# A change to a kernel

A Trainium2 kernel in Tile for eight cores. Each change is traced through the code before it is run; then its result is given, and at the end why.

## The inputs

From the reference program:

~~~python
kernel_name = 'mk_hybrid_d1_jaxref_r8_7be352'
~~~

The reference program's inputs, by name, type and shape, before any split over the cores:

~~~text
L0_attn_a_x: bfloat16 [2, 512, 256]
L0_attn_a_qkv: bfloat16 [256, 768]
L0_attn_a_o_proj: bfloat16 [256, 256]
L0_attn_a_gamma: bfloat16 [256]
L0_attn_a_beta: bfloat16 [256]
L0_attn_b_D_param: bfloat16 [256]
L0_attn_b_log_dt: bfloat16 [256]
L0_attn_b_A_real_log: bfloat16 [256, 8]
L0_attn_b_A_imag: bfloat16 [256, 8]
L0_attn_b_C_re: bfloat16 [256, 8]
L0_attn_b_C_im: bfloat16 [256, 8]
L0_ffn_gate_w: bfloat16 [256, 768]
L0_ffn_up_w: bfloat16 [256, 768]
L0_ffn_down_w: bfloat16 [768, 256]
L0_ffn_gate_scale: bfloat16 [768]
L0_ffn_up_scale: bfloat16 [768]
L0_ffn_down_scale: bfloat16 [256]
~~~

## The kernel

This version passes the check below.

~~~python
import math
import concourse.bass as bass
from concourse import mybir
from concourse.libnrt import PhysicalAddress, get_dma_mask_from_physical, logical_to_physical_core_id
F32 = mybir.dt.float32
BF16 = mybir.dt.bfloat16
U16 = mybir.dt.uint16
ALU = mybir.AluOpType
ACTF = mybir.ActivationFunctionType
ENG = mybir.EngineType
EPS = 1e-5
ALL8 = ("core_a", "core_b", "hbm")
def input_shard_spec():
    return {
        "L0_ffn_gate_w": (None, ALL8),
        "L0_ffn_up_w": (None, ALL8),
        "L0_ffn_down_w": (None, ALL8),
        "L0_ffn_gate_scale": (ALL8,),
        "L0_ffn_up_scale": (ALL8,),
        "L0_ffn_down_scale": (ALL8,),
    }
def kernel(tc, ins, outs):
    nc = tc.nc
    x = ins["L0_attn_a_x"]
    out = outs[0]
    V, S, G, T = nc.vector, nc.scalar, nc.gpsimd, nc.tensor
    groups = [list(range(8))]
    MAGIC = 1.5 * 2.0 ** 20
    with (
        nc.allow_non_contiguous_dma(reason="small parameter vectors"),
        nc.allow_low_precision(reason="bf16 operands"),
        tc.tile_pool(name="sb", bufs=1) as sb,
        tc.tile_pool(name="ps", bufs=1, space=bass.MemoryType.PSUM) as psp,
    ):
        def ps(bank, shape, dt=F32, name="pst"):
            return psp.tile(shape, dt, tag=f"b{bank}", name=name)
        def t_(shape, dt, name):
            return sb.tile(shape, dt, name=name)
        wall = t_([128, 8, 576], BF16, "wall")
        kall = t_([128, 8, 256], BF16, "kall")
        vall = t_([128, 8, 256], BF16, "vall")
        gat = t_([128, 8, 256], BF16, "gat")
        xo = t_([128, 256], BF16, "xo")
        mask = t_([128, 512], BF16, "mask")
        dmy = t_([128, 512], BF16, "dmy")
        pdm = psp.tile([128, 512], F32, tag="spin", name="pdm")
        X = psp.tile([128, 256], F32, tag="X", name="X")
        def spin(n, w=512):
            for _ in range(n):
                T.matmul(pdm[:, 0:w], dmy[:, 0:128], dmy[:, 0:w], start=True, stop=True)
        with (
            tc.collective(replica_groups=groups, shared_outs=[wall[:], kall[:], vall[:], gat[:]], sems=6) as cc,
            tc.manual_schedule(engines={ENG.PE, ENG.DVE, ENG.Activation, ENG.Pool, ENG.SP}),
        ):
            S.preload_act_table_set("natural_log_exp_and_others")
            xrows = x.rearrange("b s h -> (b s) h").rearrange("(p r) h -> p r h", r=8)
            for arm in tc.SwitchCoreId([ENG.SP], n=256):
                nc.sync.dma_start(out=xo[:], in_=xrows[:, arm.logical % 8, :])
            wqk = t_([128, 2, 512], BF16, "wqk")
            wv_ = t_([128, 2, 256], BF16, "wv_")
            gb = t_([128, 4], BF16, "gb")
            wraw = t_([128, 576], BF16, "wraw")
            wsc = t_([128, 576], BF16, "wsc")
            wrow = t_([1, 224], BF16, "wrow")
            wo = t_([128, 2, 256], BF16, "wo")
            s4in = t_([128, 4, 2, 8], BF16, "s4in")
            s4v = t_([128, 2, 2], BF16, "s4v")
            qkv = ins["L0_attn_a_qkv"]
            def s4load(e, i, nm):
                e.dma_start(out=s4in[:, i], in_=ins[f"L0_attn_b_{nm}"][:, :].rearrange("(c p) n -> p c n", p=128))
            def s4vec(e, i, nm):
                e.dma_start(out=s4v[:, i], in_=ins[f"L0_attn_b_{nm}"][:].rearrange("(c p) -> p c", p=128))
            nc.scalar.dma_start(out=gb[:, 0:2], in_=ins["L0_attn_a_gamma"][:].rearrange("(c p) -> p c", p=128))
            nc.sync.dma_start(out=wqk[:], in_=qkv[:, 0:512].rearrange("(c p) n -> p c n", p=128))
            nc.scalar.dma_start(out=gb[:, 2:4], in_=ins["L0_attn_a_beta"][:].rearrange("(c p) -> p c", p=128))
            for i, nm in enumerate(("gate", "up")):
                nc.sync.dma_start(out=wraw[:, 192 * i:192 * i + 192].rearrange("p (c i) -> p c i", c=2),
                                  in_=ins[f"L0_ffn_{nm}_w"][:, :].rearrange("(c p) i -> p c i", p=128))
            nc.scalar.dma_start(out=wv_[:], in_=qkv[:, 512:768].rearrange("(c p) n -> p c n", p=128))
            nc.sync.dma_start(out=wraw[:, 384:576].rearrange("p (k o) -> p k o", k=6),
                              in_=ins["L0_ffn_down_w"][:, :].rearrange("(p k) o -> p k o", k=6))
            for nm, o, n in (("gate", 0, 96), ("up", 96, 96), ("down", 192, 32)):
                nc.sync.dma_start(out=wrow[0:1, o:o + n], in_=ins[f"L0_ffn_{nm}_scale"][:].unsqueeze(0))
            nc.sync.dma_start(out=wo[:], in_=ins["L0_attn_a_o_proj"][:, :].rearrange("(c p) n -> p c n", p=128))
            s4load(nc.sync, 0, "A_real_log")
            s4load(nc.sync, 2, "C_re")
            s4load(nc.sync, 3, "C_im")
            s4vec(nc.sync, 1, "D_param")
            V.memset(dmy[:], 0.0)
            spin(7)
            ident2 = t_([128, 256], BF16, "ident2")
            ident = ident2[:, 0:128]
            gbf = t_([128, 4], F32, "gbf")
            ones = t_([128, 128], BF16, "ones")
            G.memset(ident2[:], 1.0)
            G.affine_select(out=ident, in_=ident, pattern=[[-1, 128]], compare_op=ALU.is_equal,
                            fill=0.0, base=0, channel_multiplier=1)
            V.memset(mask[:], 0.0)
            s4vec(G, 0, "log_dt")
            s4load(G, 1, "A_imag")
            for arm in tc.SwitchCoreId([ENG.Pool], n=256):
                for b in range(2):
                    mk = mask[64 * b:64 * b + 64, :].rearrange("p (k r j) -> p k r j", k=4, r=8)
                    G.affine_select(out=mk, in_=mk, pattern=[[-128, 4], [-1, 8], [-8, 16]], compare_op=ALU.is_ge,
                                    fill=-1e36, base=arm.logical % 8, channel_multiplier=8)
            upad = t_([128, 2, 2, 128], BF16, "upad")
            V.memset(upad[:], 0.0)
            V.memset(ones[:], 1.0)
            mhalf = t_([128, 1], F32, "mhalf")
            V.memset(mhalf[:], -0.5)
            epsc = t_([128, 2], F32, "epsc")
            V.memset(epsc[:, 0:1], EPS)
            V.memset(epsc[:, 1:2], EPS * EPS)
            sts = t_([128, 3, 9], F32, "sts")
            V.memset(sts[:], 0.0)
            V.memset(sts[:, :, 8:9], 256 * EPS)
            st = t_([128, 6], F32, "st")
            V.bn_stats(out=st[:], in_=xo[:])
            mv = t_([128, 2], F32, "mv")
            V.bn_aggr(out=mv[:], in_=st[:])
            rr = t_([128, 2], F32, "rr")
            lr = t_([128, 2], F32, "lr")
            S.activation(lr[:, 1:2], mv[:, 1:2], ACTF.Ln, scale=1.0 + EPS, bias=epsc[:, 1:2])
            S.activation(rr[:, 1:2], lr[:, 1:2], ACTF.Exp, scale=-0.5)
            S.activation(lr[:, 0:1], mv[:, 1:2], ACTF.Ln, bias=epsc[:, 0:1])
            S.activation(rr[:, 0:1], lr[:, 0:1], ACTF.Exp, scale=-0.5)
            xc = t_([128, 256], BF16, "xc")
            V.tensor_scalar(out=xc[:], in0=xo[:], scalar1=mv[:, 0:1], scalar2=None, op0=ALU.subtract)
            dr = t_([128, 128], BF16, "dr")
            V.tensor_scalar(out=dr[:], in0=ident, scalar1=rr[:, 1:2], scalar2=None, op0=ALU.mult)
            V.tensor_copy(out=gbf[:, 0:2], in_=gb[:, 0:2])
            V.tensor_copy(out=gbf[:, 2:4], in_=gb[:, 2:4])
            nown = t_([128, 256], BF16, "nown")
            V.tensor_scalar(out=nown[:], in0=xo[:], scalar1=mv[:, 0:1], scalar2=rr[:, 1:2],
                            op0=ALU.subtract, op1=ALU.mult)
            pn = [ps(1 + hc, [128, 8, 16], F32, f"pn{hc}") for hc in range(2)]
            for hc in range(2):
                T.matmul(pn[hc][:], xc[:, 128 * hc:128 * hc + 128], dr[:], start=True, stop=True)
            pkT = ps(0, [128, 2, 256], BF16, "pkT")
            for kc in range(2):
                for c in range(2):
                    T.transpose(pkT[:, kc, 128 * c:128 * c + 128], wqk[:, c, 256 + 128 * kc:384 + 128 * kc], ident)
            spin(1)
            xnT = t_([128, 256], BF16, "xnT")
            xnv = xnT[:].rearrange("p (j q) -> p q j", q=16)
            V.tensor_scalar(out=xnv[:, 0:8], in0=pn[0][:], scalar1=gbf[:, 0:1],
                            scalar2=gbf[:, 2:3], op0=ALU.mult, op1=ALU.add)
            S.activation(xnv[:, 8:16], pn[1][:], ACTF.Identity, scale=gbf[:, 1:2], bias=gbf[:, 3:4])
            dt_ = t_([128, 2], F32, "dt_")
            AA = t_([128, 2, 2, 8], F32, "AA")
            inc_k = cc.remote_dma_broadcast_einops(kall[:], xnT[:], remote_sem=cc.sems[0], repeat="R p f -> S p R f")
            inc_v = cc.remote_dma_broadcast_einops(vall[:], nown[:], remote_sem=cc.sems[1],
                                                   repeat="R (c j) f -> S (R j) c f", sizes={"j": 16})
            wkT = t_([128, 2, 256], BF16, "wkT")
            S.copy(wkT[:], pkT[:])
            pq = [ps(3 + kc, [128, 128], F32, f"pq{kc}") for kc in range(2)]
            for kc in range(2):
                for hc in range(2):
                    T.matmul(pq[kc][:], wqk[:, hc, 128 * kc:128 * kc + 128], xnv[:, 8 * hc:8 * hc + 8],
                             start=hc == 0, stop=hc == 1)
            wE = t_([128, 576], BF16, "wE")
            wt = t_([128, 576], F32, "wt")
            wq = t_([128, 576], BF16, "wq")
            wp = t_([128, 16, 36], BF16, "wp")
            V.tensor_scalar(out=wE[:].bitcast(U16), in0=wraw[:].bitcast(U16), scalar1=0x7F80, scalar2=None,
                            op0=ALU.bitwise_and)
            V.tensor_scalar(out=wE[:], in0=wE[:], scalar1=2.0 ** -6, scalar2=MAGIC, op0=ALU.max, op1=ALU.mult)
            qT = t_([128, 2, 128], BF16, "qT")
            V.tensor_scalar(out=qT[:, 0, :], in0=pq[0][:], scalar1=1.0 / 16, scalar2=None, op0=ALU.mult)
            S.mul(qT[:, 1, :], pq[1][:], 1.0 / 16)
            S.activation(dt_[:], s4v[:, 0], ACTF.Exp)
            S.activation(AA[:, 0], s4in[:, 0], ACTF.Exp)
            _n = [0]
            def t16(w=1):
                _n[0] += 1
                return sb.tile([128, w, 2, 8] if w > 1 else [128, 2, 8], F32, name=f"s4t{_n[0]}")
            def tt(a, b_, op, o=None, w=1):
                o = t16(w)[:] if o is None else o
                G.tensor_tensor(out=o, in0=a, in1=b_, op=op)
                return o
            def ts(a, s1, op0, s2=None, op1=None):
                o = t16()
                kw_ = {} if op1 is None else {"op1": op1}
                G.tensor_scalar(out=o[:], in0=a, scalar1=s1, scalar2=s2, op0=op0, **kw_)
                return o[:]
            def two(a):
                return a.unsqueeze(1).to_broadcast([128, 2, 2, 8])
            dtb = dt_[:].unsqueeze(2).to_broadcast([128, 2, 8])
            G.tensor_copy(out=AA[:, 1], in_=s4in[:, 1])
            dim = tt(AA[:, 1], dtb, ALU.mult)
            big = 1.5 * 2.0 ** 23
            c1 = float(int(2 * math.pi * 256)) / 256
            c2 = 2 * math.pi - c1
            kk = ts(dim, 1.0 / (2 * math.pi), ALU.mult, big, ALU.add)
            kk = ts(kk, big, ALU.subtract)
            red = tt(dim, ts(kk, c1, ALU.mult), ALU.subtract)
            dre = tt(AA[:, 0], dtb, ALU.mult)
            red = tt(red, ts(kk, c2, ALU.mult), ALU.subtract)
            pi_lo = 3.1415925
            red = ts(red, pi_lo, ALU.min, -pi_lo, ALU.max)
            sq = tt(AA[:], AA[:], ALU.mult, w=2)
            den = tt(sq[:, 0], sq[:, 1], ALU.add)
            pu = [ps(1 + c, [128, 128], F32, f"pu{c}") for c in range(2)]
            for c in range(2):
                for kc in range(2):
                    T.matmul(pu[c][:], wkT[:, kc, 128 * c:128 * c + 128], qT[:, kc, :], start=kc == 0, stop=kc == 1)
            udst = [upad[:, c, :, :].rearrange("p b (e j) -> p (b e) j", e=2)[:, 0:4:3, :] for c in range(2)]
            V.tensor_copy(out=udst[0], in_=pu[0][:].rearrange("p (b j) -> p b j", b=2))
            S.copy(udst[1], pu[1][:].rearrange("p (b j) -> p b j", b=2))
            V.tensor_tensor(out=wt[:], in0=wraw[:], in1=wE[:], op=ALU.add)
            V.tensor_tensor(out=wq[:], in0=wt[:], in1=wE[:], op=ALU.subtract)
            pvT = ps(0, [128, 2, 256], BF16, "pvT")
            for kc in range(2):
                for c in range(2):
                    T.transpose(pvT[:, kc, 128 * c:128 * c + 128], wv_[:, c, 128 * kc:128 * kc + 128], ident)
            pws = ps(5, [128, 224], F32, "pws")
            T.matmul(pws[:], ones[0:1, :], wrow[:], start=True, stop=True)
            psc = [ps(3 + th, [128, 256], F32, f"psc{th}") for th in range(2)]
            for th in range(2):
                T.matmul(psc[th][:], ident, mask[:, 256 * th:256 * th + 256], start=True, stop=False)
            psT = [ps(1 + b, [128, 4, 64], F32, f"psT{b}") for b in range(2)]
            for b in range(2):
                for k in range(4):
                    T.matmul(psT[b][:, k, :], mask[:, 128 * k:128 * k + 128], ident[:, 64 * b:64 * b + 64],
                             start=k == 0, stop=False, skip_group_check=True)
            wvT = t_([128, 2, 256], BF16, "wvT")
            S.copy(wvT[:], pvT[:])
            S.copy(wsc[:, 0:384].rearrange("p (w c i) -> p w c i", w=2, c=2),
                   pws[:, 0:192].rearrange("p (w i) -> p w i", w=2).unsqueeze(2).to_broadcast([128, 2, 2, 96]))
            S.copy(wsc[:, 384:576].rearrange("p (k e) -> p k e", k=6),
                   pws[:, 192:224].unsqueeze(1).to_broadcast([128, 6, 32]))
            gu, dn = slice(0, 384), slice(384, 576)
            V.tensor_tensor(out=wp[:, :, 0:24].rearrange("p i (c k) -> p c i k", c=4),
                            in0=wq[:, gu].rearrange("p (c i k) -> p c i k", c=4, i=16),
                            in1=wsc[:, gu].rearrange("p (c i k) -> p c i k", c=4, i=16), op=ALU.mult)
            V.tensor_tensor(out=wp[:, :, 24:36].rearrange("p i (k e) -> p k i e", e=2),
                            in0=wq[:, dn].rearrange("p (k i e) -> p k i e", i=16, e=2),
                            in1=wsc[:, dn].rearrange("p (k i e) -> p k i e", i=16, e=2), op=ALU.mult)
            inc_w = cc.remote_dma_broadcast_einops(wall[:], wp[:].rearrange("p i q -> p (i q)"),
                                                   remote_sem=cc.sems[2], repeat="R p f -> S p R f")
            rs = t_([128, 2], F32, "rs")
            V.tensor_scalar(out=rs[:, 0:1], in0=rr[:, 0:1], scalar1=1.0, scalar2=None, op0=ALU.add)
            V.tensor_scalar(out=rs[:, 1:2], in0=mv[:, 0:1], scalar1=rr[:, 0:1], scalar2=-1.0, op0=ALU.mult, op1=ALU.mult)
            ee = t16()
            S.activation(ee[:], dre, ACTF.Exp, scale=-1.0)
            ee = ee[:]
            cc.wait_inc(cc.sems[0], inc_k, acquire=[kall[:]])
            kvf = kall[:].rearrange("p r (j q) -> p (r j) q", q=16)
            for th in range(2):
                for b in range(2):
                    for hc in range(2):
                        q0 = 8 * hc + 4 * b + 2 * th
                        T.matmul(psc[th][:], upad[:, hc, b, :], kvf[:, :, q0:q0 + 2].rearrange("p t q -> p q t"),
                                 start=False, stop=(b == 1 and hc == 1))
            for b in range(2):
                for k in range(4):
                    for hc in range(2):
                        T.matmul(psT[b][:, k, :], kvf[:, :, 8 * hc + 4 * b + k], upad[:, hc, b, 64 * b:64 * b + 64],
                                 start=False, stop=False, skip_group_check=True)
            mx = t_([128, 2], F32, "mx")
            for th in range(2):
                V.tensor_reduce(out=mx[:, th:th + 1], in_=psc[th][:], op=ALU.max, axis=mybir.AxisListType.X)
            nm = t_([128, 1], BF16, "nm")
            V.tensor_scalar(out=nm[:], in0=mx[:, 0:1], scalar1=mx[:, 1:2], scalar2=-1.0, op0=ALU.max, op1=ALU.mult)
            pvo = [ps(0, [128, 256], F32, "pvo0"), ps(5, [128, 256], F32, "pvo1")]
            for hc in range(2):
                for kc in range(2):
                    T.matmul(pvo[hc][:], wvT[:, kc, 128 * hc:128 * hc + 128], wo[:, kc, :], start=kc == 0, stop=kc == 1)
            for b in range(2):
                T.matmul(psT[b][:], nm[:].to_broadcast([128, 128]),
                         ident[:, 64 * b:64 * b + 64].unsqueeze(1).to_broadcast([128, 4, 64]),
                         start=False, stop=True, skip_group_check=True)
            wvo = t_([128, 2, 256], BF16, "wvo")
            res = t_([128, 256], F32, "res")
            S.activation(res[:], xo[:], ACTF.Identity, scale=rs[:, 0:1], bias=rs[:, 1:2])
            PT = t_([128, 2, 4, 64], BF16, "PT")
            for b in range(2):
                S.activation(PT[:, b], psT[b][:], ACTF.Exp)
            V.tensor_scalar(out=wvo[:, 0, :], in0=pvo[0][:], scalar1=gbf[:, 0:1], scalar2=None, op0=ALU.mult)
            V.tensor_scalar(out=wvo[:, 1, :], in0=pvo[1][:], scalar1=gbf[:, 1:2], scalar2=None, op0=ALU.mult)
            bv = t_([128, 2], BF16, "bv")
            pb = ps(0, [128, 2], F32, "pb")
            for kc in range(2):
                for c in range(2):
                    T.matmul(pb[:, kc:kc + 1], wv_[:, c, 128 * kc:128 * kc + 128], gb[:, 2 + c:3 + c],
                             start=c == 0, stop=c == 1)
            V.tensor_copy(out=bv[:], in_=pb[:])
            for kc in range(2):
                T.matmul(X[:], bv[:, kc:kc + 1].to_broadcast([128, 128]), wo[:, kc, :], start=kc == 0, stop=kc == 1)
            V.tensor_tensor(out=X[:], in0=X[:], in1=res[:], op=ALU.add)
            cc.wait_inc(cc.sems[1], inc_v, acquire=[vall[:]])
            po = [ps(3 + b, [128, 2, 64], F32, f"po{b}") for b in range(2)]
            def pv(b):
                for hc in range(2):
                    for k in range(4):
                        T.matmul(po[b][:, hc, :], vall[:, 4 * b + k, 128 * hc:128 * hc + 128], PT[:, b, k, :],
                                 start=k == 0, stop=k == 3)
            pv(0)
            psb = ps(5, [128, 2, 64], F32, "psb")
            for k in range(4):
                T.matmul(psb[:], ones[:], PT[:, :, k, :], start=k == 0, stop=k == 3)
            pv(1)
            rinv = t_([128, 2, 64], F32, "rinv")
            V.reciprocal(rinv[:], psb[:])
            oT = t_([128, 2, 2, 64], BF16, "oT")
            for b in range(2):
                V.tensor_tensor(out=oT[:, :, b, :], in0=po[b][:],
                                in1=rinv[:, b, :].unsqueeze(1).to_broadcast([128, 2, 64]), op=ALU.mult)
            for hc in range(2):
                T.matmul(X[:], oT[:, hc].rearrange("p b q -> p (b q)"), wvo[:, hc, :], start=False, stop=hc == 1,
                         skip_group_check=True)
            iden = t16()
            V.reciprocal(iden[:], den)
            S.preload_act_table(ACTF.Silu)
            s1, s2 = t16(), t16()
            S.activation(s1[:], red, ACTF.Sin)
            S.activation(s2[:], red, ACTF.Sin, scale=0.5)
            s1, s2 = s1[:], s2[:]
            G.affine_select(out=ident2[:, 128:256], in_=ident2[:, 128:256], pattern=[[-1, 128]],
                            compare_op=ALU.is_equal, fill=0.0, base=64, channel_multiplier=1)
            G.memset(ident2[64:128, 128:256], 0.0)
            CC = s4in[:, 2:4]
            a1 = tt(CC, two(AA[:, 0]), ALU.mult, w=2)
            a2 = tt(CC, two(AA[:, 1]), ALU.mult, w=2)
            W_ = t16(2)
            tt(a1[:, 0], a2[:, 1], ALU.subtract, W_[:, 0])
            tt(a2[:, 0], a1[:, 1], ALU.add, W_[:, 1])
            em1 = ts(ee, -1.0, ALU.add)
            ee2 = ts(ee, 2.0, ALU.mult)
            wn = tt(W_[:], two(iden[:]), ALU.mult, w=2)
            N = t16(2)
            R3 = t16(4)
            krow = t_([128, 2, 256], BF16, "krow")
            kw = t_([128, 2, 2], BF16, "kw")
            tt(ee, s1, ALU.mult, N[:, 1])
            q2 = tt(tt(s2, s2, ALU.mult), ee2, ALU.mult)
            tt(em1, q2, ALU.subtract, N[:, 0])
            def s4_post():
                p1 = tt(N[:], two(wn[:, 0]), ALU.mult, w=2)
                p2 = tt(N[:], two(wn[:, 1]), ALU.mult, w=2)
                tt(p1[:, 0], p2[:, 1], ALU.subtract, R3[:, 0])
                tt(p1[:, 1], p2[:, 0], ALU.add, R3[:, 1])
                tt(R3[:, 0:2], N[:], ALU.mult, R3[:, 2:4])
            def s4_sums():
                ks = t_([128, 4, 2], F32, "ks")
                V.tensor_reduce(out=ks[:], in_=R3[:], op=ALU.add, axis=mybir.AxisListType.X)
                k1 = t_([128, 2], F32, "k1")
                V.tensor_tensor(out=k1[:], in0=ks[:, 2], in1=ks[:, 3], op=ALU.subtract)
                V.tensor_tensor(out=k1[:], in0=k1[:], in1=ks[:, 0], op=ALU.add)
                V.scalar_tensor_tensor(out=kw[:, 0], in0=ks[:, 0], scalar=-2.0, in1=s4v[:, 1], op0=ALU.mult, op1=ALU.add)
                V.tensor_scalar(out=kw[:, 1], in0=k1[:], scalar1=-2.0, scalar2=None, op0=ALU.mult)
            def s4_rows():
                pkr = ps(4, [128, 2, 256], F32, "pkr")
                for i in range(2):
                    for c in range(2):
                        T.matmul(pkr[:, i, 128 * c:128 * c + 128], kw[:, i, c:c + 1].to_broadcast([128, 128]), ident,
                                 start=True, stop=True)
                S.copy(krow[:], pkr[:])
            cc.wait_inc(cc.sems[2], inc_w, acquire=[wall[:]])
            def norm(i, tag):
                V.bn_stats(out=sts[:, i, 0:6], in_=X[:])
                m_ = t_([128, 2], F32, f"m_{tag}")
                V.bn_aggr(out=m_[:], in_=sts[:, i])
                r_ = t_([128, 1], F32, f"r_{tag}")
                G.tensor_tensor(out=r_[:], in0=m_[:, 1:2], in1=mhalf[:], op=ALU.pow)
                xc_ = t_([128, 256], BF16, f"xc_{tag}")
                V.tensor_scalar(out=xc_[:], in0=X[:], scalar1=m_[:, 0:1], scalar2=None, op0=ALU.subtract)
                return xc_, r_
            wv = wall[:].rearrange("p c (i q) -> p (c i) q", q=36)
            def ffn(i, tag, hook=None, hook2=None):
                xc_, r_ = norm(i, tag)
                spin(3)
                dr_ = t_([128, 128], BF16, f"dr_{tag}")
                V.tensor_scalar(out=dr_[:], in0=ident, scalar1=r_[:], scalar2=None, op0=ALU.mult)
                if hook:
                    hook()
                p_ = [ps(hc, [128, 128], F32, f"p_{tag}{hc}") for hc in range(2)]
                for hc in range(2):
                    T.matmul(p_[hc][:], xc_[:, 128 * hc:128 * hc + 128], dr_[:], start=True, stop=True)
                nT = t_([128, 2, 128], BF16, f"nT_{tag}")
                V.tensor_copy(out=nT[:, 0, :], in_=p_[0][:])
                S.copy(nT[:, 1, :], p_[1][:])
                fT = t_([128, 6, 128], BF16, f"fT_{tag}")
                sg = t_([128, 6, 128], F32, f"sg_{tag}")
                for what, k0, n, bk in (("g", 0, 1, 2), ("u", 0, 1, 3), ("g", 1, 2, 4), ("u", 1, 2, 5),
                                        ("g", 3, 2, 0), ("u", 3, 2, 1), ("g", 5, 1, 2), ("u", 5, 1, 3)):
                    p2 = ps(bk, [128, n, 128], F32, f"p{what}_{tag}{k0}")
                    for k in range(n):
                        for hc in range(2):
                            T.matmul(p2[:, k, :], wv[:, :, (12 if what == "u" else 0) + 6 * hc + k0 + k], nT[:, hc, :],
                                     start=hc == 0, stop=hc == 1)
                    if what == "g":
                        S.activation(sg[:, k0:k0 + n, :], p2[:], ACTF.Silu)
                    else:
                        V.tensor_tensor(out=fT[:, k0:k0 + n, :], in0=p2[:], in1=sg[:, k0:k0 + n, :], op=ALU.mult)
                if hook2:
                    hook2()
                for k in range(6):
                    T.matmul(X[:], fT[:, k, :], wv[:, :, 24 + 2 * k:26 + 2 * k], start=False, stop=k == 5,
                             skip_group_check=True)
            ffn(0, "f1", s4_post, s4_sums)
            s4_rows()
            xz, rz = norm(1, "z")
            spin(3)
            ab = t_([128, 2, 256], BF16, "ab")
            V.tensor_tensor(out=ab[:], in0=xz[:].unsqueeze(1).to_broadcast([128, 2, 256]), in1=krow[:], op=ALU.mult)
            dz = t_([128, 256], BF16, "dz")
            V.tensor_scalar(out=dz[:], in0=ident2[:], scalar1=rz[:], scalar2=None, op0=ALU.mult)
            for i in range(2):
                T.matmul(X[:], dz[:, 128 * i:128 * i + 128], ab[:, i, :], start=False, stop=i == 1,
                         skip_group_check=True)
            ffn(2, "f2")
            fo = t_([128, 256], BF16, "fo")
            S.copy(fo[:], X[:])
            orows = out.rearrange("b s h -> (b s) h").rearrange("(p r) h -> p r h", r=8)
            for i, (p0, p1, e) in enumerate(((0, 32, nc.scalar), (32, 80, nc.sync), (80, 128, nc.sync))):
                rows = slice(p0, p1)
                inc = cc.remote_dma_broadcast_einops(gat[rows], fo[rows, :], remote_sem=cc.sems[3 + i],
                                                     repeat="R p f -> S p R f")
                cc.wait_inc(cc.sems[3 + i], inc, acquire=[gat[rows]])
                e.dma_start(out=orows[rows], in_=gat[rows])
~~~

## The check

Each version is built for the chip and then run in the instruction-level simulator with its race detector on. The run must end, and the outputs must be finite and agree with the reference within bounds. A version can fail by a data race, a semaphore race, a deadlock, NaN or inf, wrong values, a read of memory that it has not written, or a refusal by the build. The simulator fills memory that was never written with NaN and refuses most reads of bytes that still belong to an earlier tile. Tile gives a tile its slot at its first write; tiles of one tag take their slots in the order in which the code first writes them, while other ready work may be reordered; a deadlock over slots is found when the kernel is built.

## Change 1, to the kernel above

~~~diff
--- before.py
+++ after.py
@@ -25,7 +25,7 @@
     out = outs[0]
     V, S, G, T = nc.vector, nc.scalar, nc.gpsimd, nc.tensor
     groups = [list(range(8))]
-    MAGIC = 1.5 * 2.0 ** 20
+    MAGIC = 1.5 * 2.0 ** 4
     with (
         nc.allow_non_contiguous_dma(reason="small parameter vectors"),
         nc.allow_low_precision(reason="bf16 operands"),
@@ -56,8 +56,8 @@
             xrows = x.rearrange("b s h -> (b s) h").rearrange("(p r) h -> p r h", r=8)
             for arm in tc.SwitchCoreId([ENG.SP], n=256):
                 nc.sync.dma_start(out=xo[:], in_=xrows[:, arm.logical % 8, :])
-            wqk = t_([128, 2, 512], BF16, "wqk")
-            wv_ = t_([128, 2, 256], BF16, "wv_")
+            wqkv = t_([128, 2, 768], BF16, "wqkv")
+            wqk, wv_ = wqkv[:, :, 0:512], wqkv[:, :, 512:768]
             gb = t_([128, 4], BF16, "gb")
             wraw = t_([128, 576], BF16, "wraw")
             wsc = t_([128, 576], BF16, "wsc")
@@ -71,18 +71,17 @@
             def s4vec(e, i, nm):
                 e.dma_start(out=s4v[:, i], in_=ins[f"L0_attn_b_{nm}"][:].rearrange("(c p) -> p c", p=128))
             nc.scalar.dma_start(out=gb[:, 0:2], in_=ins["L0_attn_a_gamma"][:].rearrange("(c p) -> p c", p=128))
-            nc.sync.dma_start(out=wqk[:], in_=qkv[:, 0:512].rearrange("(c p) n -> p c n", p=128))
+            nc.sync.dma_start(out=wqkv[:], in_=qkv[:, :].rearrange("(c p) n -> p c n", p=128))
             nc.scalar.dma_start(out=gb[:, 2:4], in_=ins["L0_attn_a_beta"][:].rearrange("(c p) -> p c", p=128))
             for i, nm in enumerate(("gate", "up")):
                 nc.sync.dma_start(out=wraw[:, 192 * i:192 * i + 192].rearrange("p (c i) -> p c i", c=2),
                                   in_=ins[f"L0_ffn_{nm}_w"][:, :].rearrange("(c p) i -> p c i", p=128))
-            nc.scalar.dma_start(out=wv_[:], in_=qkv[:, 512:768].rearrange("(c p) n -> p c n", p=128))
+            s4load(nc.scalar, 0, "A_real_log")
             nc.sync.dma_start(out=wraw[:, 384:576].rearrange("p (k o) -> p k o", k=6),
                               in_=ins["L0_ffn_down_w"][:, :].rearrange("(p k) o -> p k o", k=6))
+            nc.sync.dma_start(out=wo[:], in_=ins["L0_attn_a_o_proj"][:, :].rearrange("(c p) n -> p c n", p=128))
             for nm, o, n in (("gate", 0, 96), ("up", 96, 96), ("down", 192, 32)):
                 nc.sync.dma_start(out=wrow[0:1, o:o + n], in_=ins[f"L0_ffn_{nm}_scale"][:].unsqueeze(0))
-            nc.sync.dma_start(out=wo[:], in_=ins["L0_attn_a_o_proj"][:, :].rearrange("(c p) n -> p c n", p=128))
-            s4load(nc.sync, 0, "A_real_log")
             s4load(nc.sync, 2, "C_re")
             s4load(nc.sync, 3, "C_im")
             s4vec(nc.sync, 1, "D_param")
@@ -140,7 +139,10 @@
             for kc in range(2):
                 for c in range(2):
                     T.transpose(pkT[:, kc, 128 * c:128 * c + 128], wqk[:, c, 256 + 128 * kc:384 + 128 * kc], ident)
-            spin(1)
+            pvT = ps(5, [128, 2, 256], BF16, "pvT")
+            for kc in range(2):
+                for c in range(2):
+                    T.transpose(pvT[:, kc, 128 * c:128 * c + 128], wv_[:, c, 128 * kc:128 * kc + 128], ident)
             xnT = t_([128, 256], BF16, "xnT")
             xnv = xnT[:].rearrange("p (j q) -> p q j", q=16)
             V.tensor_scalar(out=xnv[:, 0:8], in0=pn[0][:], scalar1=gbf[:, 0:1],
@@ -159,17 +161,17 @@
                     T.matmul(pq[kc][:], wqk[:, hc, 128 * kc:128 * kc + 128], xnv[:, 8 * hc:8 * hc + 8],
                              start=hc == 0, stop=hc == 1)
             wE = t_([128, 576], BF16, "wE")
-            wt = t_([128, 576], F32, "wt")
+            wt = t_([128, 576], BF16, "wt")
             wq = t_([128, 576], BF16, "wq")
             wp = t_([128, 16, 36], BF16, "wp")
+            qT = t_([128, 2, 128], BF16, "qT")
+            V.tensor_scalar(out=qT[:, 0, :], in0=pq[0][:], scalar1=1.0 / 16, scalar2=None, op0=ALU.mult)
             V.tensor_scalar(out=wE[:].bitcast(U16), in0=wraw[:].bitcast(U16), scalar1=0x7F80, scalar2=None,
                             op0=ALU.bitwise_and)
             V.tensor_scalar(out=wE[:], in0=wE[:], scalar1=2.0 ** -6, scalar2=MAGIC, op0=ALU.max, op1=ALU.mult)
-            qT = t_([128, 2, 128], BF16, "qT")
-            V.tensor_scalar(out=qT[:, 0, :], in0=pq[0][:], scalar1=1.0 / 16, scalar2=None, op0=ALU.mult)
             S.mul(qT[:, 1, :], pq[1][:], 1.0 / 16)
-            S.activation(dt_[:], s4v[:, 0], ACTF.Exp)
-            S.activation(AA[:, 0], s4in[:, 0], ACTF.Exp)
+            wvT = t_([128, 2, 256], BF16, "wvT")
+            S.copy(wvT[:], pvT[:])
             _n = [0]
             def t16(w=1):
                 _n[0] += 1
@@ -207,14 +209,20 @@
             udst = [upad[:, c, :, :].rearrange("p b (e j) -> p (b e) j", e=2)[:, 0:4:3, :] for c in range(2)]
             V.tensor_copy(out=udst[0], in_=pu[0][:].rearrange("p (b j) -> p b j", b=2))
             S.copy(udst[1], pu[1][:].rearrange("p (b j) -> p b j", b=2))
+            S.activation(dt_[:], s4v[:, 0], ACTF.Exp)
+            S.activation(AA[:, 0], s4in[:, 0], ACTF.Exp)
             V.tensor_tensor(out=wt[:], in0=wraw[:], in1=wE[:], op=ALU.add)
             V.tensor_tensor(out=wq[:], in0=wt[:], in1=wE[:], op=ALU.subtract)
-            pvT = ps(0, [128, 2, 256], BF16, "pvT")
+            pws = ps(0, [128, 226], F32, "pws")
             for kc in range(2):
                 for c in range(2):
-                    T.transpose(pvT[:, kc, 128 * c:128 * c + 128], wv_[:, c, 128 * kc:128 * kc + 128], ident)
-            pws = ps(5, [128, 224], F32, "pws")
-            T.matmul(pws[:], ones[0:1, :], wrow[:], start=True, stop=True)
+                    T.matmul(pws[:, 224 + kc:225 + kc], wv_[:, c, 128 * kc:128 * kc + 128], gb[:, 2 + c:3 + c],
+                             start=c == 0, stop=c == 1)
+            T.matmul(pws[:, 0:224], ones[0:1, :], wrow[:], start=True, stop=True)
+            pvo = ps(5, [128, 2, 256], F32, "pvo")
+            for hc in range(2):
+                for kc in range(2):
+                    T.matmul(pvo[:, hc, :], wvT[:, kc, 128 * hc:128 * hc + 128], wo[:, kc, :], start=kc == 0, stop=kc == 1)
             psc = [ps(3 + th, [128, 256], F32, f"psc{th}") for th in range(2)]
             for th in range(2):
                 T.matmul(psc[th][:], ident, mask[:, 256 * th:256 * th + 256], start=True, stop=False)
@@ -223,21 +231,12 @@
                 for k in range(4):
                     T.matmul(psT[b][:, k, :], mask[:, 128 * k:128 * k + 128], ident[:, 64 * b:64 * b + 64],
                              start=k == 0, stop=False, skip_group_check=True)
-            wvT = t_([128, 2, 256], BF16, "wvT")
-            S.copy(wvT[:], pvT[:])
+            bv = t_([128, 2], BF16, "bv")
+            S.copy(bv[:], pws[:, 224:226])
             S.copy(wsc[:, 0:384].rearrange("p (w c i) -> p w c i", w=2, c=2),
                    pws[:, 0:192].rearrange("p (w i) -> p w i", w=2).unsqueeze(2).to_broadcast([128, 2, 2, 96]))
             S.copy(wsc[:, 384:576].rearrange("p (k e) -> p k e", k=6),
                    pws[:, 192:224].unsqueeze(1).to_broadcast([128, 6, 32]))
-            gu, dn = slice(0, 384), slice(384, 576)
-            V.tensor_tensor(out=wp[:, :, 0:24].rearrange("p i (c k) -> p c i k", c=4),
-                            in0=wq[:, gu].rearrange("p (c i k) -> p c i k", c=4, i=16),
-                            in1=wsc[:, gu].rearrange("p (c i k) -> p c i k", c=4, i=16), op=ALU.mult)
-            V.tensor_tensor(out=wp[:, :, 24:36].rearrange("p i (k e) -> p k i e", e=2),
-                            in0=wq[:, dn].rearrange("p (k i e) -> p k i e", i=16, e=2),
-                            in1=wsc[:, dn].rearrange("p (k i e) -> p k i e", i=16, e=2), op=ALU.mult)
-            inc_w = cc.remote_dma_broadcast_einops(wall[:], wp[:].rearrange("p i q -> p (i q)"),
-                                                   remote_sem=cc.sems[2], repeat="R p f -> S p R f")
             rs = t_([128, 2], F32, "rs")
             V.tensor_scalar(out=rs[:, 0:1], in0=rr[:, 0:1], scalar1=1.0, scalar2=None, op0=ALU.add)
             V.tensor_scalar(out=rs[:, 1:2], in0=mv[:, 0:1], scalar1=rr[:, 0:1], scalar2=-1.0, op0=ALU.mult, op1=ALU.mult)
@@ -262,10 +261,17 @@
                 V.tensor_reduce(out=mx[:, th:th + 1], in_=psc[th][:], op=ALU.max, axis=mybir.AxisListType.X)
             nm = t_([128, 1], BF16, "nm")
             V.tensor_scalar(out=nm[:], in0=mx[:, 0:1], scalar1=mx[:, 1:2], scalar2=-1.0, op0=ALU.max, op1=ALU.mult)
-            pvo = [ps(0, [128, 256], F32, "pvo0"), ps(5, [128, 256], F32, "pvo1")]
-            for hc in range(2):
-                for kc in range(2):
-                    T.matmul(pvo[hc][:], wvT[:, kc, 128 * hc:128 * hc + 128], wo[:, kc, :], start=kc == 0, stop=kc == 1)
+            gu, dn = slice(0, 384), slice(384, 576)
+            V.tensor_tensor(out=wp[:, :, 0:24].rearrange("p i (c k) -> p c i k", c=4),
+                            in0=wq[:, gu].rearrange("p (c i k) -> p c i k", c=4, i=16),
+                            in1=wsc[:, gu].rearrange("p (c i k) -> p c i k", c=4, i=16), op=ALU.mult)
+            V.tensor_tensor(out=wp[:, :, 24:36].rearrange("p i (k e) -> p k i e", e=2),
+                            in0=wq[:, dn].rearrange("p (k i e) -> p k i e", i=16, e=2),
+                            in1=wsc[:, dn].rearrange("p (k i e) -> p k i e", i=16, e=2), op=ALU.mult)
+            inc_w = cc.remote_dma_broadcast_einops(wall[:], wp[:].rearrange("p i q -> p (i q)"),
+                                                   remote_sem=cc.sems[2], repeat="R p f -> S p R f")
+            for kc in range(2):
+                T.matmul(X[:], bv[:, kc:kc + 1].to_broadcast([128, 128]), wo[:, kc, :], start=kc == 0, stop=kc == 1)
             for b in range(2):
                 T.matmul(psT[b][:], nm[:].to_broadcast([128, 128]),
                          ident[:, 64 * b:64 * b + 64].unsqueeze(1).to_broadcast([128, 4, 64]),
@@ -276,17 +282,8 @@
             PT = t_([128, 2, 4, 64], BF16, "PT")
             for b in range(2):
                 S.activation(PT[:, b], psT[b][:], ACTF.Exp)
-            V.tensor_scalar(out=wvo[:, 0, :], in0=pvo[0][:], scalar1=gbf[:, 0:1], scalar2=None, op0=ALU.mult)
-            V.tensor_scalar(out=wvo[:, 1, :], in0=pvo[1][:], scalar1=gbf[:, 1:2], scalar2=None, op0=ALU.mult)
-            bv = t_([128, 2], BF16, "bv")
-            pb = ps(0, [128, 2], F32, "pb")
-            for kc in range(2):
-                for c in range(2):
-                    T.matmul(pb[:, kc:kc + 1], wv_[:, c, 128 * kc:128 * kc + 128], gb[:, 2 + c:3 + c],
-                             start=c == 0, stop=c == 1)
-            V.tensor_copy(out=bv[:], in_=pb[:])
-            for kc in range(2):
-                T.matmul(X[:], bv[:, kc:kc + 1].to_broadcast([128, 128]), wo[:, kc, :], start=kc == 0, stop=kc == 1)
+            for hc in range(2):
+                V.tensor_scalar(out=wvo[:, hc, :], in0=pvo[:, hc, :], scalar1=gbf[:, hc:hc + 1], scalar2=None, op0=ALU.mult)
             V.tensor_tensor(out=X[:], in0=X[:], in1=res[:], op=ALU.add)
             cc.wait_inc(cc.sems[1], inc_v, acquire=[vall[:]])
             po = [ps(3 + b, [128, 2, 64], F32, f"po{b}") for b in range(2)]
@@ -296,12 +293,13 @@
                         T.matmul(po[b][:, hc, :], vall[:, 4 * b + k, 128 * hc:128 * hc + 128], PT[:, b, k, :],
                                  start=k == 0, stop=k == 3)
             pv(0)
-            psb = ps(5, [128, 2, 64], F32, "psb")
+            psb = ps(0, [128, 2, 64], F32, "psb")
             for k in range(4):
                 T.matmul(psb[:], ones[:], PT[:, :, k, :], start=k == 0, stop=k == 3)
             pv(1)
             rinv = t_([128, 2, 64], F32, "rinv")
-            V.reciprocal(rinv[:], psb[:])
+            S.activation(rinv[:], psb[:], ACTF.Ln)
+            S.activation(rinv[:], rinv[:], ACTF.Exp, scale=-1.0)
             oT = t_([128, 2, 2, 64], BF16, "oT")
             for b in range(2):
                 V.tensor_tensor(out=oT[:, :, b, :], in0=po[b][:],
~~~

### Trace

1. The diff in order.
 - `MAGIC` goes from 1.5·2^20 to 1.5·2^4.
 - `wqk` and `wv_` become slices of one tile `wqkv` [128, 2, 768], and one DMA replaces two.
 - `A_real_log` moves to the scalar queue, and `wo` loads ahead of the scale rows.
 - `spin(1)` goes, and the `pvT` transposes move up, from bank 0 to bank 5.
 - `wt` becomes BF16. The `qT[:, 0, :]` write moves ahead of the `wE` pair. `S.copy(wvT[:], pvT[:])` takes the place of the Exp writes of `dt_` and `AA[:, 0]`.
 - Those two Exp lines reappear after `S.copy(udst[1], ...)`.
 - `pws` goes to bank 0 and widens to 226 columns, with the `pb` result in columns 224:226. `pvo` becomes one tile in bank 5 and moves earlier.
 - `bv` is copied by ScalarE. The `wp` products and the `inc_w` send move after `nm`. The `bv` product into `X` moves earlier.
 - `psb` goes to bank 0, and `rinv` is made by Ln and then Exp.

2. Does the rounding trick survive `MAGIC` = 24 with a BF16 `wt`? Write a weight as m·2^e with 1 ≤ |m| < 2, so `wE` = 24·2^e. The sum lies between 22·2^e and 26·2^e, inside the binade [16, 32)·2^e. BF16 has 7 fraction bits, so its step there is 2^(e+4-7) = 2^(e-3). Before, fp32 around 1.5·2^(20+e) had the step 2^(e+20-23) = 2^(e-3). The steps are equal. The clamp at 2^-6 gives the step 2^-9 in both versions. The VectorE page of the Trainium skill gives fp32 internal compute. The sum needs about 12 bits, so it is exact before its one rounding on output. The subtraction leaves a multiple of 2^(e-3) no larger than 2^(e+1), which BF16 holds. The same quantised weights result.

3. Are the slices of `wqkv` written under that name before use? `nc.sync.dma_start(out=wqkv[:], in_=qkv[:, :]...)` covers columns 0:768 for both values of c. The old loads covered 0:512 and 512:768. The users `wqk[:, c, 256 + 128 * kc:...]` and `wv_[:, c, ...]` index the slices without `[:]`. The largest K column is 256+128+128 = 512, inside the slice. The SBUF total is unchanged here, and `wt` shrinks. `s4load` and `s4in` are defined above the new scalar-queue call. Nothing fails.

4. Who writes `dt_` and `AA[:, 0]` before their readers? The old text had `S.activation(dt_[:], s4v[:, 0], ACTF.Exp)` and `S.activation(AA[:, 0], s4in[:, 0], ACTF.Exp)` directly before `_n = [0]`. The new text, in order, runs:
 - `S.mul(qT[:, 1, :], ...)`, `S.copy(wvT[:], pvT[:])`, then `_n = [0]` and the helper definitions;
 - `dtb = dt_[:].unsqueeze(2).to_broadcast([128, 2, 8])`;
 - `G.tensor_copy(out=AA[:, 1], in_=s4in[:, 1])`;
 - `dim = tt(AA[:, 1], dtb, ALU.mult)`, a GpSimd read of all of `dt_`;
 - `kk`, `red`, `dre = tt(AA[:, 0], dtb, ALU.mult)`, then `sq = tt(AA[:], AA[:], ALU.mult, w=2)` and `den`;
 - the `pu` matmuls, the two `udst` copies, and only then the two Exp lines.
 `tt` issues its `G.tensor_tensor` at the call; it is not deferred the way `s4_post` is. So `dim`, `dre` and `sq` are traced ahead of the writes.

5. Could another line fill `dt_` earlier? `dt_ = t_([128, 2], F32, "dt_")` only names the tile, and no memset or DMA targets it. Its sole writer is the moved Exp. `AA[:, 0]` likewise has only the second moved Exp; `AA[:, 1]` is filled by the GpSimd copy. Could dependency tracking turn the order round? It follows the order of the code: a read traced before a write makes the write wait for the read, not the reverse. So the Exp comes after `dim`, which is ordered and is not a race. On every schedule `dim` reads a `dt_` that has had no write, and under the slot rule `dt_` has no slot at that point. This is a certain read of unwritten memory. If bytes were found anyway they would be NaN, and `red`, `dre` and `den` are all made from them.

6. The remaining banks. Bank 5 runs `pvT`, `pvo`, then the FFN tiles; `pvT` is 1024 B and `pvo` is 2·256·4 = 2048 B, exactly one bank. `S.copy(wvT[:], pvT[:])` precedes `pvo`, which needs `wvT` anyway. Bank 0 runs `pkT`, `pws`, `psb`, then FFN tiles, and 226·4 = 904 B fits. `pkT` is read by `S.copy(wkT[:], pkT[:])` well before `pws`. All three readers of `pws` are ScalarE copies traced before `psb`. TensorE's waits on ScalarE all point to earlier lines, so no cycle appears.

7. Do several `start=True` groups in one bank harm each other? In `pws`, column 224 finishes both c steps before column 225 starts, and the row product starts after both. In `pvo`, hc=0 finishes kc=0 and 1 before hc=1 starts. The PSUM page of the Trainium skill says that such a start clears bits over the bank, not data, so finished groups keep their sums.

8. The `X` start and the late send. `T.matmul(X[:], bv[:, kc:kc + 1]..., start=kc == 0, ...)` is still the first write of `X`, and `V.tensor_tensor(out=X[:], in0=X[:], in1=res[:], ...)` follows it. `bv` comes from `S.copy(bv[:], pws[:, 224:226])`, earlier in the code. `inc_w` is still assigned ahead of `cc.wait_inc(cc.sems[2], inc_w, ...)`, and `wp` is complete before the send.

9. `rinv` as exp(-ln(psb)): ScalarE may read PSUM, and both functions sit in the preloaded `natural_log_exp_and_others` set. The softmax sum is positive. The Silu preload comes later. This closes.

10. Weighing: the rounding change, the bank moves and the send all hold up. The one fault is the move of the two Exp writes below the GpSimd chain, and it is certain on every schedule. It is met first at `dim = tt(AA[:, 1], dtb, ALU.mult)`, whose operand `dt_` nothing has written. The forecast is a refused read of unwritten memory, with NaN on the way as the less likely form.

Verdict before the run: it reads memory that it has not written, or goes out of bounds (chance of passing: 3 in 100).

### Result

The version read memory that it had not written, or went out of bounds.

~~~text
concourse.bass_interp.WorkerFailure: Worker process crashed during simulation: 6 (exit code 1)
Worker 6 raised RuntimeError: Attempt to read data for sbuf tensor dt__1993 (id: 36) accessed memory that's uninitialized
~~~

## Trying a fix

Steps 4 and 5 found this fault: the message's `dt__1993`, reported by worker 6, is the tile `dt_` that `dim` reads unwritten. A repair must trace both Exp writes before `dtb`; ahead of `_n = [0]` also covers `dre` and `sq`, which read `AA[:, 0]`.

~~~diff
--- before.py
+++ after.py
@@ -173,4 +173,6 @@
             wvT = t_([128, 2, 256], BF16, "wvT")
             S.copy(wvT[:], pvT[:])
+            S.activation(dt_[:], s4v[:, 0], ACTF.Exp)
+            S.activation(AA[:, 0], s4in[:, 0], ACTF.Exp)
             _n = [0]
             def t16(w=1):
@@ -210,6 +212,4 @@
             V.tensor_copy(out=udst[0], in_=pu[0][:].rearrange("p (b j) -> p b j", b=2))
             S.copy(udst[1], pu[1][:].rearrange("p (b j) -> p b j", b=2))
-            S.activation(dt_[:], s4v[:, 0], ACTF.Exp)
-            S.activation(AA[:, 0], s4in[:, 0], ACTF.Exp)
             V.tensor_tensor(out=wt[:], in0=wraw[:], in1=wE[:], op=ALU.add)
             V.tensor_tensor(out=wq[:], in0=wt[:], in1=wE[:], op=ALU.subtract)
~~~

Both Exp writes now precede every reader, and their inputs are loaded by lines above them, so the unwritten read closes. No tile or byte is added. ScalarE meets the Exp lines before `S.copy(udst[1], ...)`, but they wait only for input loads, so no cycle forms. The remaining risk is a fault the crash hid, in the moved banks, the BF16 rounding or the later `inc_w` send; the trace's steps on these give none. Chance of passing: 90 in 100.

The patched version passed the check.

The run confirms that the Exp pair ahead of `_n = [0]` lets the version pass; it was not run on a chip. The patch cures the fault: the GpSimd reads now follow their writes. It gives up the change's placing of both Exps behind `S.copy(udst[1], ...)`. The try's "must trace both Exp writes before `dtb`" is too strict: `dtb` is only a view, so the write of `dt_` is needed ahead of `dim`, and that of `AA[:, 0]` ahead of `dre`. The readers may move instead: placing the lines from `dtb` to `den` below the pair would be another place to mend. Neither hunk was tested alone.

## Why change 1 failed

The deciding rule is that a read must stand after its write in the order of the code, because Tile builds its dependencies in that order; it comes from the code and the message. Before the change, both Exp lines stood directly ahead of `_n = [0]`, and so of every GpSimd read. A chip would be harmed: the chain would compute from whatever bytes `dt_` and `AA[:, 0]` hold (not run).

The trace in hindsight. The forecast was right; steps 4 and 5 decided it. The message does not name the instruction, so `dim` as the first reader met is likely, from the code.

Two statements need correction. In step 2, "about 12 bits" holds only for weights at or above the 2^-6 clamp. A smaller weight needs more bits, and one below 2^-18 may not leave the fp32 sum exact, but it still rounds to zero, so the conclusion stands. In step 5, NaN from `dt_` would not flow through `den`: `den` is made from `sq`, which reads only `AA`, so it would be spoiled by `AA[:, 0]` instead.

Recounted: 2^(4+e-7) and 2^(20+e-23) both give 2^(e-3); 226·4 = 904 bytes; 2·256·4 = 2048 bytes. The patched version keeps the `MAGIC` change, the bank moves, the late send and the Ln and Exp form of `rinv`, so within the check those doubts are settled; on a chip they are not run.

To carry over. When a reordering moves the first write of a tile, or of a part of it, find the first read of those bytes and check that it still stands after the write in the code. Count reads through a view such as `dtb`, and reads by helpers that issue their instructions at the call.
